# A change to a kernel

A Trainium2 kernel in raw Bass. Each change is traced through the code before it is run; then its result is given, and at the end why.

## The inputs

From the reference program:

~~~python
kernel_name = 'mk_hybrid_d2_jaxref_r8_728a81'
~~~

The reference program's inputs, by name, type and shape:

~~~text
L0_attn_a_x: float32 [2, 1024, 128]
L0_attn_a_W_qkv: float32 [128, 384]
L0_attn_a_b_qkv: float32 [384]
L0_attn_a_A_qkv: float32 [128, 8]
L0_attn_a_B_qkv: float32 [8, 384]
L0_attn_a_W_proj: float32 [128, 128]
L0_attn_a_b_proj: float32 [128]
L0_attn_a_A_proj: float32 [128, 8]
L0_attn_a_B_proj: float32 [8, 128]
L0_attn_b_w_attn: float32 [384, 128]
L0_attn_b_b_attn: float32 [384]
L0_attn_b_w_proj: float32 [128, 128]
L0_attn_b_b_proj: float32 [128]
L0_ffn_W_r: float32 [128, 128]
L0_ffn_W_k: float32 [128, 128]
L0_ffn_W_v: float32 [128, 128]
L0_ffn_mu_r: float32 [128]
L0_ffn_mu_k: float32 [128]
L1_attn_a_W_in: float32 [192, 128]
L1_attn_a_W_gate: float32 [192, 128]
L1_attn_a_conv_w: float32 [192, 1, 4]
L1_attn_a_conv_b: float32 [192]
L1_attn_a_W_out: float32 [128, 192]
L1_attn_a_rg_in_w: float32 [192, 192]
L1_attn_a_rg_in_b: float32 [192]
L1_attn_a_rg_gate_w: float32 [192, 192]
L1_attn_a_rg_gate_b: float32 [192]
L1_attn_a_forget_lambda: float32 [192]
L1_attn_a_mlp_gate_w: float32 [192, 128]
L1_attn_a_mlp_up_w: float32 [192, 128]
L1_attn_a_mlp_down_w: float32 [128, 192]
L1_attn_a_norm1_w: float32 [128]
L1_attn_a_norm2_w: float32 [128]
L1_attn_b_Wq: float32 [128, 128]
L1_attn_b_bq: float32 [128]
L1_attn_b_Wk: float32 [128, 128]
L1_attn_b_bk: float32 [128]
L1_attn_b_Wv: float32 [128, 128]
L1_attn_b_bv: float32 [128]
L1_attn_b_Wo: float32 [128, 128]
L1_attn_b_bo: float32 [128]
L1_ffn_Wqkv: float32 [6, 128, 3072]
L1_ffn_q_scale: float32 [6, 64]
L1_ffn_k_scale: float32 [6, 64]
L1_ffn_Wo: float32 [6, 1024, 128]
L1_ffn_ln_g: float32 [6, 128]
L1_ffn_ln_b: float32 [6, 128]
L1_ffn_W1: float32 [6, 128, 682]
L1_ffn_b1: float32 [6, 682]
L1_ffn_W2: float32 [6, 341, 128]
L1_ffn_b2: float32 [6, 128]
~~~

## The kernel

This version passes the check below. Parts that the changes do not touch are left out, as marked.

~~~python
from contextlib import ExitStack, contextmanager
import numpy as np
import concourse.bass as bass
from concourse import mybir
F32, F32R, BF16 = mybir.dt.float32, mybir.dt.float32r, mybir.dt.bfloat16
ACT = mybir.ActivationFunctionType
ALU = mybir.AluOpType
AX = mybir.AxisListType
B, N, C = 2, 1024, 128
TILES = B * N // 128
BT = N // 128
PAD = 32
XW = PAD + N + 32
# ... lines 14 to 16 left out
HEADS, HD = 16, 8
HGROUPS = B * HEADS // 4
PAIRS = 8
QC = 96
# ... lines 21 to 23 left out
INNER = 341
# ... lines 25 to 48 left out
    slot, first = i // 8 % 4, i % 32 == 0
# ... lines 50 to 63 left out
    scale = (base[None, :] ** power[:, None]).astype(np.float32)
    scale = np.concatenate([scale, scale], -1)
# ... lines 66 to 73 left out
def build(nc, I, out):
    ctx = ExitStack()
    def sb(name, shape, dt=F32):
# ... lines 77 to 83 left out
    def stage(*names):
        sems = [sem(n) for n in names]
        with nc.Block() as block:
            yield (block, *sems)
        numbers = sorted(s.num for s in sems)
        while numbers:
            n = next((n for n in range(1, len(numbers)) if numbers[n] != numbers[0] + n), len(numbers))
            nc.gpsimd.sem_clear(range(numbers[0], numbers[0] + n))
            numbers = numbers[n:]
        nc.all_engine_barrier()
    def linker(eng, s):
        count = [0]
# ... lines 96 to 101 left out
    PS = ctx.enter_context(nc.psum_tensor("PS", [128, 8, 512], F32))
# ... lines 103 to 105 left out
        at = size = 0
    arena = XT = wbuf = causal_kq = causal_qk = None
    def cut(n, at=None):
        if at is not None:
            Cut.at = at
        a = arena[:, Cut.at:Cut.at + n]
        Cut.at += n
        assert Cut.at <= Cut.size, Cut.at
        return a
    ident = sb("ident", [128, 128])
    ident_b = sb("ident_b", [128, 128], BF16)
    ones = sb("ones", [128, 128])
    consts = sb("consts", [128, 4])
    eps_ap, rms_eps, ln256 = (consts[:, n:n + 1] for n in range(3))
    stats = sb("stats", [128, TILES, 6])
# ... lines 121 to 127 stand in the diff
        Room.uses += 1
        with ExitStack() as room:
            wbuf = room.enter_context(nc.sbuf_tensor(f"wbuf_{Room.uses}", [128, 2080], F32))
# ... lines 131 to 220 left out
    def channel_mix():
        w_r, w_k, w_v = (wbuf[:, 128 * n:128 * n + 128] for n in range(3))
# ... lines 223 to 231 left out
        with stage("mixed", "made", "kmm", "kact", "kdone", "rmm", "vmm", "rdone", "vlink") as (
# ... lines 233 to 265 left out
            def _(pe):
# ... lines 267 to 279 left out
                for k in range(4):
# ... lines 281 to 283 left out
                    for t in range(4):
                        last = nc.tensor.matmul(PS[:, 4 + k % 2, 128 * t:128 * t + 128], ka[:, 512 * k + 128 * t:512 * k + 128 * t + 128],
                                                w_v, start=True, stop=True)
                    last.then_inc(vmm, 1)
    def full_attention(kind):
        with workspace(18000) as room:
            attend(kind, room)
    def attend(kind, room):
        causal = kind == "causal"
        lora = kind == "lora"
# ... lines 294 to 300 stand in the diff
        neg_max = [cut(8).bitcast(BF16) for _ in range(2)]
        rden = cut(16)
        nothing = cut(64).bitcast(BF16)
# ... lines 304 to 306 left out
        high = [rounded(f"high{m}", [128, 512]) for m in range(2)]
# ... lines 308 to 334 left out
        def first_query(hf, kt):
            return 128 * (kt - 4 * hf) if causal and kt >= 4 * hf else 0
        steps = [(hf, kt) for hf in range(2) for kt in range(8) if not causal or kt < 4 * hf + 4]
        STEPS = len(steps)
        ALL = HGROUPS * STEPS
# ... lines 340 to 351 left out
        def last_step(half):
            return half // 2 * STEPS + (second if half % 2 == 0 else STEPS) - 1
# ... lines 354 to 368 left out
        number = {name: n for n, name in enumerate(order)}
# ... lines 370 to 372 left out
        with stage("delta", "weights", "spread_made", "grouped", "b_spread", "biases", "full", "free4", "free5", "free7", "made_first", "made", "preset", "vb_ready",
# ... lines 374 to 377 left out
            def need(eng, s, value):
                if value > 0:
                    eng.wait_ge(s, value)
            def filled(eng, *name):
                n = number[name]
                eng.wait_ge(full, n + 1)
                return PS[:, RING[n % 3], :], free[n % 3]
            def taken(eng, *name):
                n = number[name]
                eng.wait_ge(free[n % 3], n // 3 + 1)
# ... lines 388 to 426 left out
            def _(pe):
# ... lines 428 to 455 left out
                def scores(u):
# ... lines 457 to 461 left out
                    masked, first_q = causal and kt >= 4 * hf, first_query(hf, kt)
                    q, k = operand["q"][i % 3], operand["k"][i % 3]
                    for h in range(2):
                        at = 32 * (2 * (u % 2) + h)
# ... lines 466 to 470 left out
                def mask_scores(u):
                    hf, kt = steps[u // 2 % STEPS]
                    if causal and kt >= 4 * hf:
                        first_q = first_query(hf, kt)
                        for h in range(2):
# ... lines 476 to 498 stand in the diff
                            piece(name[1], name[2])
                            continue
                        if name[0] == "rows":
# ... lines 502 to 522 left out
                for t in range(START, ALL + 3):
                    for slot, (g, couple) in enumerate(couples_at(t)):
# ... lines 525 to 530 left out
                        if couple:
                            mask_maximum(g, couple)
                        if 0 <= t < ALL:
# ... lines 534 to 540 stand in the diff
                def evacuate(g, f):
                    n, half = PIECES[f]
                    c = 4 * (n == "k") + g % 4
# ... lines 544 to 548 left out
                    bank, bank_free = filled(act, "piece", g, f)
# ... lines 550 to 552 left out
                def rows(half):
                    bank, bank_free = filled(act, "rows", half)
                    need(act, rows_in, 64 * (half - 1))
                    nc.scalar.copy(max_rows[half % 2][:, :], bank[0:16, 0:128]).then_inc(bank_free, 1)
                def out_half(half):
                    act.wait_ge(pv_done, last_step(half) + 1)
                    if half >= 2:
                        act.wait_ge(full, number["out", half - 2] + 1)
                    nc.scalar.copy(OT[half % 2], PS[:, 6, :]).then_inc(o_ev, 1)
# ... lines 562 to 570 stand in the diff
                for t in range(START, ALL + 3):
                    for half in range(2 * HGROUPS):
                        if last_step(half) + 2 == t:
# ... lines 574 to 677 left out
    def rg_lru():
# ... lines 679 to 684 left out
        at = [0]
# ... lines 686 to 703 left out
        for m, p, n, lo in PLACES:
# ... lines 705 to 723 left out
        number = {name: n for n, name in enumerate(order)}
# ... lines 725 to 728 left out
        with stage(*names) as (block, full, free0, free1, free2, free3, free4, free5, free6, free7, padded, alink, dlink, sp_y, sq1, rs1, h_ready,
# ... lines 730 to 732 left out
            def filled(eng, *name):
                n = number[name]
                eng.wait_ge(full, n + 1)
                return PS[:, n % 8, :], free[n % 8]
# ... lines 737 to 889 left out
            def _(dve):
# ... lines 891 to 960 left out
                for k in MAINS:
                    bank, _ = filled(dve, "y", k)
                    xs = x_tok[:, 4 * k:4 * k + 4, :].rearrange("p t c -> p (t c)")
                    nc.vector.tensor_tensor(xs, bank, xs, ALU.add)
    def window_layers():
        room = ExitStack()
# ... lines 967 to 976 stand in the diff
        kT = [own(f"kT{m}", [128, XW]) for m in range(2)]
        qT = [own(f"qT{m}", [128, QW]) for m in range(2)]
        kT_b = [own(f"kT_b{m}", [128, XW], BF16) for m in range(2)]
        qT_b = [own(f"qT_b{m}", [128, QW], BF16) for m in range(2)]
        V = [own(f"V{m}", [128, CHUNKS, 256]) for m in range(2)]
        oT = [own(f"oT{m}", [128, QW]) for m in range(2)]
        PT = [own(f"PT{m}", [128, 2, 3 * QC]) for m in range(2)]
        log_den = own("log_den", [128, 3 * QC])
# ... lines 985 to 995 stand in the diff
        R = own("R", [128, 2, QC], BF16)
        max_parts = [own(f"max_parts{g}", [128, 32], BF16) for g in range(2)]
        norms2 = [own(f"norms2_{m}", [128, 16]) for m in range(2)]
        inv_norm = [own(f"inv_norm{m}", [128, 16]) for m in range(2)]
# ... lines 1000 to 1006 stand in the diff
        GROUPS = (range(0, 5), range(5, 11))
        STEPS = ((0, (0, 1, 2)), (0, (3, 4)), (1, (5, 6, 7)), (1, (8, 9, 10)))
        def present(l, b, p):
# ... lines 1010 to 1014 left out
        def late_names(l, b, p, slot):
            a, bb, oo, yy, ff = present(l, b, p)
# ... lines 1017 to 1039 left out
        def fill(l, b, p, name):
            if isinstance(l, int):
                return IN_FIRST[b, p, name] if l == 0 else N0 + K * (DEPTH - 1) + IN_TAIL[b, p, name]
            return l * K + (N0 - K + IN_LAYER[b, p, name])
# ... lines 1044 to 1051 left out
        def need(eng, s, value):
            if not (isinstance(value, int) and value <= 0):
                eng.wait_ge(s, value)
# ... lines 1055 to 1063 left out
                position(DEPTH, 0, p)
        def item(l, b, p):
            return l * 16 + (8 * b + p)
# ... lines 1067 to 1084 stand in the diff
            def taken(eng, l, b, p, name):
                need(eng, free[bank_of(l, b, p, name)], before(l, b, p, name) + 1)
            def need_apart(eng, s, value):
                need(eng, s, value)
                if not isinstance(value, int):
                    eng.sem_inc(passed, 1)
            def taken_apart(eng, l, b, p, name):
                need_apart(eng, free[bank_of(l, b, p, name)], before(l, b, p, name) + 1)
# ... lines 1093 to 1101 stand in the diff
                        for dst, lo, at in ((scales, 0, 64 * n), (scales, 32, 64 * n + 32), (swapped, 32, 64 * n), (swapped, 0, 64 * n + 32)):
                            sp.dma_start(dst[:, at:at + 32], src[:, lo:lo + 32].broadcast_to([128, 32])).then_inc(scales_in, 16)
                def ff_weights(layer):
                    sp.dma_start(w1[:, :], I["L1_ffn_W1"][bass.ds(layer, 1), :, :].rearrange("o p n -> (o p) n")).then_inc(ff_in, 16)
                    for n, (lo, width) in enumerate(FF):
                        sp.dma_start(w2[0:width, n, :], I["L1_ffn_W2"][bass.ds(layer, 1), lo:lo + width, :].rearrange("o p n -> (o p) n")).then_inc(ff_in, 16)
                    sp.dma_start(ff_cols[:, :], I["ff_cols"][bass.ds(layer, 1), :, :].rearrange("o p n -> (o p) n")).then_inc(ff_in, 16)
# ... lines 1109 to 1115 stand in the diff
                        taken_apart(sp, l, b, 6, "Z1")
                        ff_weights(l)
                    if a and p % 2 == 1:
                        if yy:
                            need_apart(sp, full, fill(l, b, p, "Y1") + 1)
                        for m in range(2):
# ... lines 1122 to 1146 stand in the diff
                                v_weights(following, j - 2)
                qk_weights(0, 0)
                sp.dma_start(base_a[:, :, :], I["c_rot_a"].rearrange("p (t n) -> p t n", t=BT)).then_inc(bases_in, 16)
                sp.dma_start(base_b[:, :, :], I["c_rot_b"].rearrange("p (t n) -> p t n", t=BT)).then_inc(bases_in, 16)
                v_weights(0, 0)
# ... lines 1152 to 1160 stand in the diff
            @block.tensor
            def _(pe):
                def bank_for(l, b, p, name):
# ... lines 1164 to 1206 left out
                def values(r, s, pair):
                    chunks = STEPS[s][1]
                    need(pe, exp_done, r * 4 + (s + 1))
                    need(pe, o_done, r * 4 + s)
                    for i, c in enumerate(chunks):
                        for h in range(2):
                            at = 128 * (pair % 2) + 64 * h
                            nc.tensor.matmul(PS[64 * h:64 * h + 64, 6, QC * i:QC * i + QC], V[pair // 2 % 2][:, c, at:at + 64],
                                             PT[s % 2][:, h, QC * i:QC * i + QC], start=True, stop=True, tile_position=(0, 64 * h))
                    for h in range(2):
                        last = nc.tensor.matmul(PS[64 * h:64 * h + 64, 7, 0:QC * len(chunks)], ones[:, 0:64], PT[s % 2][:, h, 0:QC * len(chunks)],
                                                start=True, stop=True, tile_position=(0, 64 * h))
                    last.then_inc(pv_full, 1)
# ... lines 1220 to 1227 stand in the diff
                            else:
                                taken(pe, l, 0, 7, "X1")
# ... lines 1230 to 1238 stand in the diff
                    for g in range(2):
                        taken(pe, l, b, p, f"x{2 * g}")
                        taken(pe, l, b, p, f"x{2 * g + 1}")
                        last = nc.tensor.matmul(PS[96:128, 4, QC * g:QC * g + QC].rearrange("p (u n) -> p u n", u=2), max_parts[g][:, :],
                                                ident_b[:, :].rearrange("p (u n) -> p u n", u=2)[:, :, 0:48], start=True, stop=True,
                                                tile_position=(0, 96))
                    last.then_inc(max_turned, 1)
                def outputs(l, b, p, f):
# ... lines 1247 to 1254 left out
                    last.then_inc(full, 1)
                def late(l, b, p, slot):
                    it, phi = item(l, b, p), ff_index(l, b)
                    for name in late_names(l, b, p, slot):
                        kind, f = name[0], int(name[1])
                        if kind == "Y":
                            outputs(l, b, p, f)
# ... lines 1262 to 1273 stand in the diff
                            bank = bank_for(l, b, p, name)
                            lo = 0 if kind == "q" else 128
                            for j in range(4):
                                last = nc.tensor.transpose(bank[:, 128 * j:128 * j + 128], rot[:, 4 * f + j, lo:lo + 128], ident[:, :])
                            last.then_inc(full, 1)
                        elif kind == "N":
# ... lines 1280 to 1283 left out
                            last.then_inc(full, 1)
                        elif kind in "GA":
                            k, n = f // 3, f % 3
# ... lines 1287 to 1299 stand in the diff
                            else:
                                taken(pe, l, b, 6, "A5")
                            bank = bank_for(l, b, p, name)
                            for j in range(4):
                                lo = 512 * f + 128 * j
# ... lines 1305 to 1314 left out
                def position(l, b, p):
# ... lines 1316 to 1333 left out
                        scores(l, b, p, r, 0)
                    late(l, b, p, 1)
                    for s in range(3):
# ... lines 1337 to 1343 stand in the diff
                layers(pe, position, second_batch)
            @block.scalar
            def _(act):
                load_ln_exp()
                def bring_in(b):
                    tiles = slice(BT * b, BT * b + BT)
                    act.wait_ge(set_stat, 2 * BT * (b + 1))
                    nc.scalar.activation(rstd[:, tiles], moments[:, tiles, 1], ACT.Ln, bias=eps_ap).then_inc(set_lnv, 1)
                    act.wait_ge(set_lnv, b + 1)
# ... lines 1353 to 1362 stand in the diff
                    need(act, cross_done, item(l, b, p) * 4 + (2 * (i // 2) - 2))
                    bank, _ = filled(act, l, b, p, f"Q{i}")
                    nc.scalar.copy(raw[:, 2 * i:2 * i + 2, :].rearrange("p t n -> p (t n)"), bank).then_inc(raw_in, 1)
                def square(l, b, p, h):
                    it = item(l, b, p)
# ... lines 1368 to 1370 left out
                def inverse_norm(l, b, p, h):
                    it = item(l, b, p)
# ... lines 1373 to 1394 left out
                def late(l, b, p, slot):
# ... lines 1396 to 1401 left out
                    for name in late_names(l, b, p, slot):
                        kind, f = name[0], int(name[1])
# ... lines 1404 to 1407 left out
                        bank, bank_free = filled(act, l, b, p, name)
                        if kind == "V":
                            if isinstance(l, int) and l == 0 and (b, p, f) == (0, 0, 0):
                                act.wait_ge(consts_made, 4)
                            n = min(2, CHUNKS - 2 * f)
                            nc.scalar.copy(V[(p + 1) // 2 % 2][:, 2 * f:2 * f + n, :].rearrange("p c n -> p (c n)"), bank[:, 0:256 * n]).then_inc(bank_free, 1)
                        elif kind == "K":
                            nc.scalar.copy(kT[p % 2][:, PAD + 512 * f:PAD + 512 * f + 512], bank).then_inc(bank_free, 1)
# ... lines 1416 to 1423 stand in the diff
                            width = FF[n][1]
                            nc.scalar.activation(gated[n][0:width, 512 * k:512 * k + 512], bank[0:width, :], ACT.Gelu,
                                                 bias=ff_cols[0:width, 3 + n:4 + n]).then_inc(bank_free, 1)
# ... lines 1427 to 1435 stand in the diff
                    if a:
                        raw_copy(l, b, p, 0)
                        raw_copy(l, b, p, 1)
# ... lines 1439 to 1460 left out
                            inverse_norm(l, b, p, 1)
                        late(l, b, p, s + 2)
                bring_in(0)
# ... lines 1464 to 1479 stand in the diff
                    need(pool, add_done, it * 2 + (h - 1))
                    src = raw[:, 4 * h:4 * h + 4, :].rearrange("p t (w h d) -> p (t w) h d", w=2, h=2)
                    dst = cross[h][:, :].rearrange("p (c h d) -> p c h d", c=8, h=2)
                    tab = tab_b[:, 4 * h:4 * h + 4, :].rearrange("p t (w d) -> p (t w) d", d=64)
                    for o, other in ((0, 32), (32, 0)):
                        nc.gpsimd.tensor_tensor(dst[:, :, :, o:o + 32], src[:, :, :, other:other + 32],
                                                tab[:, :, o:o + 32].unsqueeze(2).broadcast_to([128, 8, 2, 32]), ALU.mult).then_inc(cross_done, 1)
                def cast(l, b, p, h):
                    taken_apart(pool, l, b, p, f"K{h}")
                    lo = PAD + 512 * h
                    nc.gpsimd.tensor_copy(kT_b[p % 2][:, lo:lo + 512], kT[p % 2][:, lo:lo + 512]).then_inc(cast_done, 1)
                    taken_apart(pool, l, b, p, f"q{h}")
                    lo = 512 * h
# ... lines 1493 to 1499 stand in the diff
                                                ALU.mult).then_inc(tab_b_made, 1)
                        need(pool, tab_b_made, l + 1)
# ... lines 1502 to 1539 stand in the diff
                        nc.gpsimd.memset(k[:, PAD + N:XW], 0.0).then_inc(zeroed, 1)
# ... lines 1541 to 1547 stand in the diff
                pool.wait_ge(loaded, 32)
                nc.gpsimd.tensor_copy(E[:, :, :].rearrange("p e n -> p (e n)"), st_E).then_inc(consts_made, 1)
                nc.gpsimd.tensor_copy(block_mask[:, :, :].rearrange("p c n -> p (c n)"), st_mask).then_inc(consts_made, 1)
                pool.wait_ge(bases_in, 32)
                layers(pool, position, lambda: None)
            @block.vector
            def _(dve):
                def maxima(l, b, p, g):
                    r, n = item(l, b, p) - 1, len(GROUPS[g])
                    found = max_parts[g][:, 0:12].rearrange("p (h c) -> p h c", h=2)[:, :, 0:n]
                    for h in range(2):
                        bank, bank_free = filled(dve, l, b, p, f"x{2 * g + h}")
# ... lines 1560 to 1579 left out
                def normalise(l, b, p, h):
                    it = item(l, b, p)
# ... lines 1582 to 1585 left out
                def quotients(r, s, par):
                    chunks = STEPS[s][1]
                    lo, n = QC * chunks[0], QC * len(chunks)
                    need(dve, den_done, r * 4 + (s + 1))
                    nc.vector.tensor_tensor(oT[par][:, lo:lo + n], PS[:, 6, 0:n], rec_den[s % 2][:, 0:n], ALU.mult).then_inc(o_done, 1)
                def add_to_x(l, b, p, name, tile):
                    bank, bank_free = filled(dve, l, b, p, name)
                    x = x_run[:, tile:tile + 4, :].rearrange("p t c -> p (t c)")
                    nc.vector.tensor_tensor(x, bank, x, ALU.add).then_inc(bank_free, 1)
# ... lines 1595 to 1603 stand in the diff
                            nc.vector.bn_aggr(moments[:, t, :], stats[:, t, :]).then_inc(stat, 1)
# ... lines 1605 to 1611 stand in the diff
                        if kind == "A":
                            k, n = f // 3, f % 3
                            width = FF[n][1]
                            bank, bank_free = filled(dve, l, b, p, name)
                            u = gated[n][0:width, 512 * k:512 * k + 512]
                            nc.vector.scalar_tensor_tensor(u, bank[0:width, :], ff_cols[0:width, n:n + 1], u, ALU.add, ALU.mult).then_inc(bank_free, 1)
                        elif kind == "Y":
                            add_to_x(l, b, p, name, BT * (b if p >= 2 else 1 - b) + 4 * f)
                        elif kind == "Z":
# ... lines 1621 to 1632 stand in the diff
                    if a and b == 0 and p == 0:
                        need(dve, scales_in, l * 128 + 128)
                        nc.vector.tensor_tensor(tab_a[:, :, :], base_a[:, :, :], scales[:, :].unsqueeze(1).broadcast_to([128, BT, 128]),
                                                ALU.mult).then_inc(tab_a_made, 1)
# ... lines 1637 to 1666 left out
                def bring_in(b):
                    for t in range(BT * b, BT * b + BT):
                        nc.vector.bn_stats(stats[:, t, :], x_tok[:, t, :]).then_inc(set_stat, 1)
                    for t in range(BT * b, BT * b + BT):
                        dve.wait_ge(set_stat, 2 * BT * b + t % BT + 1)
                        nc.vector.bn_aggr(moments[:, t, :], stats[:, t, :]).then_inc(set_stat, 1)
                    dve.wait_ge(set_rs, b + 1)
# ... lines 1674 to 1684 stand in the diff
                bring_in(0)
                dve.wait_ge(bases_in, 32)
                layers(dve, position, second_batch)
# ... lines 1688 to 1730 left out
        parts = a.reshape(*a.shape[:-1], -1, 4, HD)
# ... lines 1732 to 1743 left out
    for n, (lo, width) in enumerate(chunks):
# ... lines 1745 to 1756 left out
    I = {name: nc.dram_tensor("in_" + name, a.shape, mybir.dt.from_np(a.dtype), kind="ExternalInput").ap() for name, a in arrays.items()}
# ... lines 1758 to 1761 left out
~~~

## The check

Each version is built for the chip and then run in the instruction-level simulator with its race detector on. The run must end, and the outputs must be finite and agree with the reference within bounds. A version can fail by a data race, a semaphore race, a deadlock, NaN or inf, wrong values, a read of memory that it has not written, or a refusal by the build. The simulator fills memory that was never written with NaN and refuses most reads of bytes that still belong to an earlier tile. The race detector takes semaphore waits and drains, with what follows from them, as order. Queue order serves between TensorE's matmuls and transposes, except in the row-tile case below; on another engine it does not order a compute instruction's write after an earlier compute instruction's read, whatever the distance. It also counts as data races, when nothing orders them, two engines on one PSUM bank and 32-partition quadrant, reads included; two matmuls from different row tiles of one tiling mode into one bank and quadrant; and two Pool instructions in which different Q7 cores both read or both write the same 16 partitions, the cores being counted from each operand's start partition. A wait on an engine's compute instruction covers its earlier compute instructions. Most reads of SBUF or PSUM bytes last written under another tensor's name are refused, padding included.

## Change 1, to the kernel above

~~~diff
--- before.py
+++ after.py
@@ -121,7 +121,6 @@
     moments = sb("moments", [128, TILES, 2])
     rstd = sb("rstd", [128, TILES])
     x_run = sb("x_run", [128, TILES, C])
-    PRODUCTS = ((0, 0), (0, 1), (1, 0))
     @contextmanager
     def general_room():
         nonlocal XT, wbuf, causal_kq, causal_qk
@@ -294,7 +293,7 @@
         def rounded(name, shape):
             return room.enter_context(nc.sbuf_tensor(f"{name}_{Room.uses}", shape, F32R))
         VB = [cut(BT * 128, 0 if m == 0 else None).rearrange("p (t h d) -> p t h d", t=BT, h=4) for m in range(2)]
-        PT = [cut(2 * 512) for m in range(4)]
+        PT = [cut(2 * 512) for m in range(6)]
         OT = [cut(512) for m in range(2)]
         o_tok = cut(HGROUPS * BT * 32).rearrange("p (i t n) -> p i t n", i=HGROUPS, t=BT)
         maxima = cut(64).rearrange("p (h q k) -> p h q k", h=4, q=8)
@@ -476,23 +475,26 @@
                             last = nc.tensor.matmul(PS[:, 2 * (u % 2) + h, first_q:first_q + 128], ident_b[:, :], causal_kq[:, :], start=False, stop=True,
                                                     skip_group_check=True)
                         last.then_inc(st_full, 1)
-                def values(t):
+                def values(t, part):
                     i, (hf, kt) = t // STEPS, steps[t % STEPS]
-                    first_q = first_query(hf, kt)
-                    pe.wait_ge(exp_done, 2 * t + 2)
-                    if kt == 0:
-                        need(pe, o_ev, 2 * i + hf)
-                    if t % STEPS == 0:
-                        pe.wait_ge(vb_ready, i + 1)
+                    lo, hi = max(first_query(hf, kt), 256 * part), 256 * part + 256
+                    if part == 0:
+                        pe.wait_ge(exp_done, 2 * t + 2)
+                        if kt == 0:
+                            need(pe, o_ev, 2 * i + hf)
+                        if t % STEPS == 0:
+                            pe.wait_ge(vb_ready, i + 1)
                     if causal and kt > 0:
-                        for _ in range(2):
-                            nc.tensor.matmul(PS[:, 6, :].rearrange("p (a n) -> p a n", a=4), nothing, nothing.unsqueeze(1).broadcast_to([128, 4, 128]),
-                                             start=False, stop=False, skip_group_check=True)
-                    for hh in range(4):
-                        last = nc.tensor.matmul(PS[32 * hh:32 * hh + 32, 6, first_q:512], VB[i % 2][:, kt, hh, :],
-                                                PT[(2 * t + hh // 2) % 4][:, 512 * (hh % 2) + first_q:512 * (hh % 2) + 512],
-                                                start=kt == 0, stop=t == last_step(2 * i + hf), tile_position=(0, 32 * hh))
-                    last.then_inc(pv_done, 1)
+                        nc.tensor.matmul(PS[:, 6, :].rearrange("p (a n) -> p a n", a=4), nothing, nothing.unsqueeze(1).broadcast_to([128, 4, 128]),
+                                         start=False, stop=False, skip_group_check=True)
+                    if lo < hi:
+                        for hh in range(4):
+                            last = nc.tensor.matmul(PS[32 * hh:32 * hh + 32, 6, lo:hi], VB[i % 2][:, kt, hh, :],
+                                                    PT[(2 * t + hh // 2) % 6][:, 512 * (hh % 2) + lo:512 * (hh % 2) + hi],
+                                                    start=kt == 0 and part == 0, stop=t == last_step(2 * i + hf), tile_position=(0, 32 * hh),
+                                                    skip_group_check=True)
+                    if part == 1:
+                        last.then_inc(pv_done, 1)
                 def fills(t, slot):
                     for name in late(t, slot):
                         if name[0] == "piece":
@@ -534,7 +536,9 @@
                             mask_scores(2 * t + slot)
                         fills(t, slot)
                         if slot == 1 and 0 < t <= ALL:
-                            values(t - 1)
+                            values(t - 1, 0)
+                        if slot == 0 and 1 < t <= ALL + 1:
+                            values(t - 2, 1)
             @block.scalar
             def _(act):
                 load_ln_exp()
@@ -562,9 +566,9 @@
                 def exponentials(u):
                     t = u // 2
                     act.wait_ge(st_full, u + 1)
-                    need(act, pv_done, t - 1)
+                    need(act, pv_done, t - 2)
                     first_q = first_query(*steps[t % STEPS])
-                    nc.scalar.activation(PT[u % 4].rearrange("p (a n) -> p a n", a=2)[:, :, first_q:512], PS[:, 2 * (u % 2):2 * (u % 2) + 2, first_q:512],
+                    nc.scalar.activation(PT[u % 6].rearrange("p (a n) -> p a n", a=2)[:, :, first_q:512], PS[:, 2 * (u % 2):2 * (u % 2) + 2, first_q:512],
                                          ACT.Exp).then_inc(exp_done, 1)
                 for f in range(4):
                     evacuate(0, f)
@@ -967,10 +971,8 @@
         Room.uses += 1
         def own(name, shape, dt=F32):
             return room.enter_context(nc.sbuf_tensor(f"{name}_{Room.uses}", shape, dt))
-        x_parts = [[own(f"x_{name}{b}", [128, XW], F32R) for name in ("high", "low")] for b in range(B)]
-        w_qk, w_v, w_o = own("w_qk", [128, 256]), own("w_v", [128, 2, 128]), [own(f"w_o{m}", [128, C]) for m in range(2)]
-        wqk_parts = [own(f"w_qk_{name}", [128, 256], F32R) for name in ("high", "low")]
-        wv_parts = [own(f"w_v_{name}", [128, 256], F32R) for name in ("high", "low")]
+        x_turned = [own(f"x_turned{b}", [128, XW]) for b in range(B)]
+        w_qk, w_v, w_o = ([own(f"{name}{m}", shape) for m in range(2)] for name, shape in (("w_qk", [128, 256]), ("w_v", [128, 2, 128]), ("w_o", [128, C])))
         raw, rot = own("raw", [128, BT, 256]), own("rot", [128, BT, 256])
         cross = [own(f"cross{m}", [128, 1024]) for m in range(2)]
         squares = own("squares", [128, 1024])
@@ -985,11 +987,10 @@
         rec_den = [own(f"rec_den{m}", [128, 3 * QC]) for m in range(2)]
         base_a, base_b, tab_a, tab_b = (own(name, [128, BT, 128]) for name in ("base_a", "base_b", "tab_a", "tab_b"))
         scales, swapped = own("scales", [128, 128]), own("swapped", [128, 128])
-        xs = own("xs", [128, BT, C])
-        n_parts = [own(f"n_{name}", [128, N], F32R) for name in ("high", "low")]
+        xs, staged = own("xs", [128, 2, BT, C // 2]), own("staged", [128, BT, C // 2])
+        nT = own("nT", [128, N])
         gated = [own(f"gated{n}", [128, N]) for n in range(3)]
         w1, w2 = own("w1", [128, 2 * INNER]), own("w2", [128, 3, C])
-        w1_parts = [own(f"w1_{name}", [128, 2 * INNER], F32R) for name in ("high", "low")]
         ff_cols, b2_row = own("ff_cols", [128, 8]), own("b2_row", [128, C])
         E = own("E", [128, 14, 128], BF16)
         block_mask = own("block_mask", [128, 7, KB], BF16)
@@ -1000,7 +1001,6 @@
         floors = own("floors", [128, 2])
         st_E, st_mask = (V[m][:, :, :].rearrange("p c n -> p (c n)")[:, 0:n] for m, n in ((0, 14 * 128), (1, 7 * KB)))
         normed_tok = gated[0][:, :].rearrange("p (t c) -> p t c", t=BT)
-        nT = gated[1]
         def shifted_columns(part, f):
             lo = PAD + 512 * f
             return part[0:64, lo:lo + 512], part[64:128, lo + 1:lo + 513 - f]
@@ -1067,18 +1067,18 @@
         def ff_index(l, b):
             return l * 2 + (b - 1)
         FF = [(0, 128), (128, 128), (256, INNER - 256)]
-        with stage("full", "free0", "free1", "free2", "free3", "max_turned", "rows_made", "wqk_in", "wqk_split", "wv_in", "wv_split", "wo_in", "scales_in", "tab_a_made", "tab_b_made",
+        with stage("full", "free0", "free1", "free2", "free3", "max_turned", "rows_made", "wqk_in", "wv_in", "wo_in", "scales_in", "tab_a_made", "tab_b_made",
                    "st_full", "exp_done", "pv_full", "ln_done", "den_done", "o_done",
                    "raw_in", "sq_done", "red_done", "bounded", "ln2_done", "rn_ready", "cross_done", "add_done", "rot_done", "cast_done",
-                   "ff_in", "w1_split", "xs_in", "b2_added", "stat", "lnv", "rs", "normed", "nl_done", "xh_in", "passed",
-                   "bases_in", "loaded", "zeroed", "consts_made", "set_stat", "set_lnv", "set_rs", "set_normed", "set_turned", "set_high", "set_low") as (
-                block, full, free0, free1, free2, free3, max_turned, rows_made, wqk_in, wqk_split, wv_in, wv_split, wo_in, scales_in, tab_a_made, tab_b_made,
+                   "ff_in", "staged_in", "xs_in", "b2_added", "stat", "lnv", "rs", "normed", "passed",
+                   "bases_in", "loaded", "zeroed", "consts_made", "set_stat", "set_lnv", "set_rs", "set_normed", "set_turned", "set_in") as (
+                block, full, free0, free1, free2, free3, max_turned, rows_made, wqk_in, wv_in, wo_in, scales_in, tab_a_made, tab_b_made,
                 st_full, exp_done, pv_full, ln_done, den_done, o_done,
                 raw_in, sq_done, red_done, bounded, ln2_done, rn_ready, cross_done, add_done, rot_done, cast_done,
-                ff_in, w1_split, xs_in, b2_added, stat, lnv, rs, normed, nl_done, xh_in, passed,
-                bases_in, loaded, zeroed, consts_made, set_stat, set_lnv, set_rs, set_normed, set_turned, set_high, set_low):
+                ff_in, staged_in, xs_in, b2_added, stat, lnv, rs, normed, passed,
+                bases_in, loaded, zeroed, consts_made, set_stat, set_lnv, set_rs, set_normed, set_turned, set_in):
             free = (free0, free1, free2, free3)
-            X_ZEROED, ZEROED = 10, 26
+            X_ZEROED, ZEROED = 6, 22
             def filled(eng, l, b, p, name):
                 need(eng, full, fill(l, b, p, name) + 1)
                 return PS[:, bank_of(l, b, p, name), :], free[bank_of(l, b, p, name)]
@@ -1093,9 +1093,9 @@
             @block.sync
             def _(sp):
                 def qk_weights(layer, p):
-                    sp.dma_start(w_qk[:, :], I["w_pairs"][bass.ds(layer * PAIRS + p, 1), :, 0:256].rearrange("o p n -> (o p) n")).then_inc(wqk_in, 16)
+                    sp.dma_start(w_qk[p % 2][:, :], I["w_pairs"][bass.ds(layer * PAIRS + p, 1), :, 0:256].rearrange("o p n -> (o p) n")).then_inc(wqk_in, 16)
                 def v_weights(layer, j):
-                    sp.dma_start(w_v[:, :, :], I["w_pairs"][bass.ds(layer * PAIRS + 2 * j, 2), :, 256:384].rearrange("o p n -> p o n")).then_inc(wv_in, 16)
+                    sp.dma_start(w_v[j % 2][:, :, :], I["w_pairs"][bass.ds(layer * PAIRS + 2 * j, 2), :, 256:384].rearrange("o p n -> p o n")).then_inc(wv_in, 16)
                 def scale_rows(layer):
                     for n, name in enumerate(("L1_ffn_q_scale", "L1_ffn_k_scale")):
                         src = I[name][bass.ds(layer, 1), :]
@@ -1109,7 +1109,6 @@
                     sp.dma_start(b2_row[:, :], I["L1_ffn_b2"][bass.ds(layer, 1), :].broadcast_to([128, C])).then_inc(ff_in, 16)
                 def position(l, b, p):
                     a, bb, oo, yy, ff = present(l, b, p)
-                    it = item(l, b, p)
                     following = l if b == 0 or not a else (l + 1) % DEPTH if isinstance(l, int) else sp.snap((l + 1) % DEPTH)
                     if ff and p == 7 and b == 0:
                         taken_apart(sp, l, b, 6, "Z0")
@@ -1122,25 +1121,22 @@
                             src = I["w_out_pairs"][bass.ds(l * PAIRS + (p - 1 + m), 1), :, :]
                             sp.dma_start(w_o[m][:, :], src.rearrange("o p n -> (o p) n")).then_inc(wo_in, 16)
                     if ff and p == 1:
-                        taken_apart(sp, l, b, 1, "Y0")
-                        taken(sp, l, b, 1, "Y1")
-                        src = x_run[:, BT * (1 - b):BT * (1 - b) + BT, :]
-                        sp.dma_start(xs[:, :, 0:64], src[:, :, 0:64]).then_inc(xs_in, 16)
-                        sp.dma_start(xs[1:128, :, 64:128], src[0:127, :, 64:128]).then_inc(xs_in, 16)
-                        sp.dma_start(xs[0:1, 1:BT, 64:128], src[127:128, 0:BT - 1, 64:128]).then_inc(xs_in, 16)
+                        need(sp, staged_in, ff_index(l, b) * 2 + 2)
+                        sp.dma_start(xs[1:128, 1, :, :], staged[0:127, :, :]).then_inc(xs_in, 16)
+                        sp.dma_start(xs[0:1, 1, 1:BT, :], staged[127:128, 0:BT - 1, :]).then_inc(xs_in, 16)
                     if a:
                         if b == 1 and p == 1:
                             need(sp, tab_a_made, l + 1)
                             need(sp, tab_b_made, l + 1)
                             scale_rows(following)
-                        need_apart(sp, wqk_split, it * 2 + 4)
+                        need_apart(sp, full, fill(l, b, p, "Q3") + 1)
                         if p < 6:
                             qk_weights(l, p + 2)
                         else:
                             qk_weights(following, p - 6)
                         if p % 2 == 0:
                             j = p // 2
-                            need(sp, wv_split, ff_index(l, b) * 8 + (8 + 2 * j + 4))
+                            need(sp, full, fill(l, b, p, "V5") + 1)
                             if j < 2:
                                 v_weights(l, j + 2)
                             else:
@@ -1152,9 +1148,7 @@
                 scale_rows(0)
                 sp.dma_start(st_E, I["c_E"]).then_inc(loaded, 16)
                 sp.dma_start(st_mask, I["c_blocks"]).then_inc(loaded, 16)
-                sp.wait_ge(wqk_split, 2)
                 qk_weights(0, 1)
-                sp.wait_ge(wv_split, 2)
                 v_weights(0, 1)
                 ff_weights(0)
                 layers(sp, position, lambda: None)
@@ -1220,8 +1214,8 @@
                 def query_keys(l, b, p, i):
                     if i == 0:
                         if isinstance(l, int) and l == 0 and p == 0:
-                            pe.wait_ge(set_low, 4 * b + 4)
-                        need(pe, wqk_split, item(l, b, p) * 2 + 2)
+                            pe.wait_ge(set_in, 2 * b + 2)
+                        need(pe, wqk_in, item(l, b, p) * 16 + 16)
                         if p == 0 and not isinstance(l, int):
                             if b == 0:
                                 taken(pe, l - 1, 1, 7, "X1")
@@ -1230,9 +1224,8 @@
                     bank = bank_for(l, b, p, f"Q{i}")
                     for j in range(2):
                         t = 2 * i + j
-                        for n, (m, w) in enumerate(PRODUCTS):
-                            last = nc.tensor.matmul(bank[:, 256 * j:256 * j + 256], x_parts[b][m][:, PAD + 128 * t:PAD + 128 * t + 128], wqk_parts[w][:, :],
-                                                    start=n == 0, stop=n == 2)
+                        last = nc.tensor.matmul(bank[:, 256 * j:256 * j + 256], x_turned[b][:, PAD + 128 * t:PAD + 128 * t + 128], w_qk[p % 2][:, :],
+                                                start=True, stop=True)
                     last.then_inc(full, 1)
                 def max_rows(l, b, p):
                     need(pe, exp_done, (item(l, b, p) - 1) * 4)
@@ -1262,12 +1255,11 @@
                         elif kind == "V":
                             j = (p + 1) // 2
                             if f == 0:
-                                need(pe, wv_split, phi * 8 + (8 + 2 * j + 2))
+                                need(pe, wv_in, phi * 64 + (64 + 16 * j + 16))
                             bank = bank_for(l, b, p, name)
                             for c in range(2 * f, min(2 * f + 2, CHUNKS)):
-                                for n, (m, w) in enumerate(PRODUCTS):
-                                    last = nc.tensor.matmul(bank[:, 256 * (c % 2):256 * (c % 2) + 256], x_parts[b][m][:, QC * c:QC * c + 128], wv_parts[w][:, :],
-                                                            start=n == 0, stop=n == 2)
+                                last = nc.tensor.matmul(bank[:, 256 * (c % 2):256 * (c % 2) + 256], x_turned[b][:, QC * c:QC * c + 128],
+                                                        w_v[j % 2][:, :, :].rearrange("p o n -> p (o n)"), start=True, stop=True)
                             last.then_inc(full, 1)
                         elif kind in "Kq":
                             need(pe, rot_done, it * 2 + (f + 1))
@@ -1287,13 +1279,10 @@
                             lo, width = FF[n]
                             at = INNER + lo if kind == "G" else lo
                             if kind == "G" and n == 0:
-                                need(pe, nl_done, phi * 2 + (k + 1))
-                                need(pe, w1_split, (l + b) * 2)
+                                taken(pe, l, b, 3, f"N{k}")
+                                need(pe, ff_in, (l + b) * 96)
                             bank = bank_for(l, b, p, name)
-                            for m, (w, x) in enumerate(PRODUCTS):
-                                last = nc.tensor.matmul(bank[0:width, :], w1_parts[w][:, at:at + width], n_parts[x][:, 512 * k:512 * k + 512],
-                                                        start=m == 0, stop=m == 2)
-                            last.then_inc(full, 1)
+                            nc.tensor.matmul(bank[0:width, :], w1[:, at:at + width], nT[:, 512 * k:512 * k + 512], start=True, stop=True).then_inc(full, 1)
                         elif kind == "Z":
                             if f == 0:
                                 taken(pe, l, b, 5, "A2")
@@ -1337,7 +1326,7 @@
                         if bb:
                             scores(l, b, p, r, s + 1)
                             if isinstance(l, int) and l == 0 and (b, p) == (0, 1) and s == 0:
-                                pe.wait_ge(set_low, 8)
+                                pe.wait_ge(set_in, 4)
                             values(r, s, (p + 7) % 8)
                         late(l, b, p, s + 2)
                 turn_in(0)
@@ -1353,10 +1342,10 @@
                     nc.scalar.activation(rstd[:, tiles], rstd[:, tiles], ACT.Exp, scale=-0.5).then_inc(set_rs, 1)
                     act.wait_ge(zeroed, ZEROED if b else X_ZEROED)
                     for k in range(2 * b, 2 * b + 2):
-                        own_token, next_token = shifted_columns(x_parts[b][0], k % 2)
+                        own_token, next_token = shifted_columns(x_turned[b], k % 2)
                         act.wait_ge(set_turned, k + 1)
                         nc.scalar.copy(own_token, PS[0:64, 4 + k, :])
-                        nc.scalar.copy(next_token, PS[64:128, 4 + k, 0:512 - k % 2]).then_inc(set_high, 1)
+                        nc.scalar.copy(next_token, PS[64:128, 4 + k, 0:512 - k % 2]).then_inc(set_in, 1)
                 def second_batch():
                     bring_in(1)
                 def raw_copy(l, b, p, i):
@@ -1416,8 +1405,7 @@
                         elif kind == "q":
                             nc.scalar.copy(qT[p % 2][:, 512 * f:512 * f + 512], bank).then_inc(bank_free, 1)
                         elif kind == "N":
-                            nc.scalar.activation(nT[:, 512 * f:512 * f + 512], bank, ACT.Identity, scale=ff_cols[:, 6:7], bias=ff_cols[:, 7:8])
-                            nc.scalar.activation(n_parts[0][:, 512 * f:512 * f + 512], bank, ACT.Identity, scale=ff_cols[:, 6:7],
+                            nc.scalar.activation(nT[:, 512 * f:512 * f + 512], bank, ACT.Identity, scale=ff_cols[:, 6:7],
                                                  bias=ff_cols[:, 7:8]).then_inc(bank_free, 1)
                         elif kind == "G":
                             k, n = f // 3, f % 3
@@ -1427,9 +1415,9 @@
                             if f == 5:
                                 load_ln_exp()
                         elif kind == "X":
-                            own_token, next_token = shifted_columns(x_parts[1 - b][0], f)
+                            own_token, next_token = shifted_columns(x_turned[1 - b], f)
                             nc.scalar.copy(own_token, bank[0:64, :])
-                            nc.scalar.copy(next_token, bank[64:128, 0:512 - f]).then_inc(xh_in, 1)
+                            nc.scalar.copy(next_token, bank[64:128, 0:512 - f]).then_inc(bank_free, 1)
                 def position(l, b, p):
                     a, bb, oo, yy, ff = present(l, b, p)
                     r = item(l, b, p) - 1
@@ -1464,16 +1452,6 @@
                 layers(act, position, second_batch)
             @block.gpsimd
             def _(pool):
-                def split(parts, w, loaded, count, done, number):
-                    need(pool, loaded, count)
-                    nc.gpsimd.tensor_tensor(parts[0][:, :].rearrange("p (i n) -> p i n", i=2), w.rearrange("p (i n) -> p i n", i=2),
-                                            ones[:, :].unsqueeze(1).broadcast_to([128, 2, 128]), ALU.mult).then_inc(done, 1)
-                    need(pool, done, number * 2 + 1)
-                    nc.gpsimd.tensor_tensor(parts[1][:, :], w, parts[0][:, :], ALU.subtract).then_inc(done, 1)
-                def split_qk(number):
-                    split(wqk_parts, w_qk[:, :], wqk_in, number * 16 + 16, wqk_split, number)
-                def split_v(number):
-                    split(wv_parts, w_v[:, :, :].rearrange("p o n -> p (o n)"), wv_in, number * 16 + 16, wv_split, number)
                 def cross_terms(l, b, p, h):
                     it = item(l, b, p)
                     need(pool, raw_in, it * 4 + (2 * h + 2))
@@ -1493,7 +1471,7 @@
                     nc.gpsimd.tensor_copy(qT_b[p % 2][:, lo:lo + 512], qT[p % 2][:, lo:lo + 512]).then_inc(cast_done, 1)
                 def position(l, b, p):
                     a, bb, oo, yy, ff = present(l, b, p)
-                    it, phi = item(l, b, p), ff_index(l, b)
+                    phi = ff_index(l, b)
                     if a and b == 0 and p == 0:
                         need(pool, scales_in, l * 128 + 128)
                         nc.gpsimd.tensor_tensor(tab_b[:, :, :], base_b[:, :, :], swapped[:, :].unsqueeze(1).broadcast_to([128, BT, 128]),
@@ -1502,38 +1480,25 @@
                     if a:
                         cross_terms(l, b, p, 0)
                         cross_terms(l, b, p, 1)
-                        need(pool, full, fill(l, b, p, "Q3") + 1)
-                        split_qk(it + 1)
+                    if ff and p == 1:
+                        taken_apart(pool, l, b, 1, "Y0")
+                        taken_apart(pool, l, b, 1, "Y1")
+                        src = x_run[:, BT * (1 - b):BT * (1 - b) + BT, :]
+                        nc.gpsimd.tensor_copy(xs[:, 0, :, :], src[:, :, 0:64]).then_inc(staged_in, 1)
+                        nc.gpsimd.tensor_copy(staged[:, :, :], src[:, :, 64:128]).then_inc(staged_in, 1)
                     if a:
                         cast(l, b, p, 0)
                         cast(l, b, p, 1)
-                    if ff and p == 3:
-                        for f in range(2):
-                            taken(pool, l, b, p, f"N{f}")
-                            nc.gpsimd.tensor_tensor(n_parts[1][:, 512 * f:512 * f + 512], nT[:, 512 * f:512 * f + 512], n_parts[0][:, 512 * f:512 * f + 512],
-                                                    ALU.subtract).then_inc(nl_done, 1)
-                    if a:
-                        if p % 2 == 0:
-                            need(pool, full, fill(l, b, p, "V5") + 1)
-                            split_v(phi * 4 + (4 + p // 2 + 1))
-                    if a and b == 1 and p == 0:
-                        need_apart(pool, ff_in, l * 96 + 96)
-                        nc.gpsimd.tensor_copy(w1_parts[0][:, :], w1[:, :]).then_inc(w1_split, 1)
-                        need(pool, w1_split, l * 2 + 1)
-                        nc.gpsimd.tensor_tensor(w1_parts[1][:, :], w1[:, :], w1_parts[0][:, :], ALU.subtract).then_inc(w1_split, 1)
                     if ff and p == 2:
                         need(pool, ff_in, (l + b) * 96)
-                        need(pool, xs_in, phi * 48 + 48)
+                        need(pool, staged_in, phi * 2 + 2)
                         x = x_run[:, BT * (1 - b):BT * (1 - b) + BT, :]
                         nc.gpsimd.tensor_tensor(x, x, b2_row[:, :].unsqueeze(1).broadcast_to([128, BT, C]), ALU.add).then_inc(b2_added, 1)
                 nc.gpsimd.memset(floors[:, 0:1], -1e-24).then_inc(zeroed, 1)
                 nc.gpsimd.memset(floors[:, 1:2], 65536e-24).then_inc(zeroed, 1)
                 for b in range(B):
-                    for part in x_parts[b]:
-                        nc.gpsimd.memset(part[:, 0:PAD + 1].bitcast(F32), 0.0).then_inc(zeroed, 1)
-                        nc.gpsimd.memset(part[:, PAD + N:XW].bitcast(F32), 0.0).then_inc(zeroed, 1)
-                split_qk(0)
-                split_v(0)
+                    nc.gpsimd.memset(x_turned[b][:, 0:PAD + 1], 0.0).then_inc(zeroed, 1)
+                    nc.gpsimd.memset(x_turned[b][:, PAD + N:XW], 0.0).then_inc(zeroed, 1)
                 for m in range(2):
                     for k in (kT[m], kT_b[m]):
                         nc.gpsimd.memset(k[:, 0:PAD], 0.0).then_inc(zeroed, 1)
@@ -1541,7 +1506,7 @@
                     for z in (qT[m][:, N:QW], qT_b[m][:, N:QW], max_parts[m][:, :]):
                         nc.gpsimd.memset(z, 0.0).then_inc(zeroed, 1)
                 nc.gpsimd.memset(R[:, :, :], 0.0).then_inc(zeroed, 1)
-                nc.gpsimd.memset(xs[0:1, 0, 64:128], 0.0).then_inc(zeroed, 1)
+                nc.gpsimd.memset(xs[0:1, 1, 0, :], 0.0).then_inc(zeroed, 1)
                 pool.wait_ge(zeroed, ZEROED)
                 for g in range(2):
                     nc.gpsimd.tensor_copy(R[0:QC, g, :], ident_b[0:QC, 0:QC]).then_inc(consts_made, 1)
@@ -1595,9 +1560,9 @@
                 def late(l, b, p, slot):
                     phi, ff = ff_index(l, b), present(l, b, p)[4]
                     if ff and p == 2 and slot == 2:
-                        need(dve, xs_in, phi * 48 + 48)
+                        need(dve, xs_in, phi * 32 + 32)
                         for t in range(BT):
-                            nc.vector.bn_stats(stats[:, t, :], xs[:, t, :]).then_inc(stat, 1)
+                            nc.vector.bn_stats(stats[:, t, :], xs[:, :, t, :]).then_inc(stat, 1)
                     if ff and p == 2 and slot == 3:
                         need_apart(dve, stat, phi * 16 + 8)
                         for t in range(BT):
@@ -1605,7 +1570,7 @@
                     if ff and p == 3 and slot in (1, 2):
                         need(dve, rs, phi + 1)
                         for t in range(4 * slot - 4, 4 * slot):
-                            nc.vector.tensor_scalar(normed_tok[:, t, :], xs[:, t, :], moments[:, t, 0:1], rstd[:, t:t + 1],
+                            nc.vector.tensor_scalar(normed_tok[:, t, :].rearrange("p (h e) -> p h e", h=2), xs[:, :, t, :], moments[:, t, 0:1], rstd[:, t:t + 1],
                                                     ALU.subtract, ALU.mult).then_inc(normed, 1)
                     for name in late_names(l, b, p, slot):
                         kind, f = name[0], int(name[1])
@@ -1621,12 +1586,6 @@
                             if f == 0:
                                 need(dve, b2_added, phi + 1)
                             add_to_x(l, b, p, name, BT * (1 - b) + 4 * f)
-                        elif kind == "X":
-                            need(dve, xh_in, phi * 2 + (f + 1))
-                            bank, bank_free = filled(dve, l, b, p, name)
-                            high, low = (shifted_columns(part, f) for part in x_parts[1 - b])
-                            nc.vector.tensor_tensor(low[0], bank[0:64, :], high[0], ALU.subtract)
-                            nc.vector.tensor_tensor(low[1], bank[64:128, 0:512 - f], high[1], ALU.subtract).then_inc(bank_free, 1)
                 def position(l, b, p):
                     a, bb, oo, yy, ff = present(l, b, p)
                     r = item(l, b, p) - 1
@@ -1674,11 +1633,6 @@
                     for t in range(BT * b, BT * b + BT):
                         nc.vector.tensor_scalar(x_run[:, t, :], x_tok[:, t, :], moments[:, t, 0:1], rstd[:, t:t + 1],
                                                 ALU.subtract, ALU.mult).then_inc(set_normed, 1)
-                    for k in range(2 * b, 2 * b + 2):
-                        high, low = (shifted_columns(part, k % 2) for part in x_parts[b])
-                        dve.wait_ge(set_high, k + 1)
-                        nc.vector.tensor_tensor(low[0], PS[0:64, 4 + k, :], high[0], ALU.subtract).then_inc(set_low, 1)
-                        nc.vector.tensor_tensor(low[1], PS[64:128, 4 + k, 0:512 - k % 2], high[1], ALU.subtract).then_inc(set_low, 1)
                 def second_batch():
                     bring_in(1)
                     dve.wait_ge(zeroed, ZEROED)
~~~

### Trace

1. Hunks in order.
 - `PRODUCTS` is removed.
 - attend: `PT` goes from 4 to 6 cuts. `values(t, part)` is split into column halves of bank 6, with `pv_done` raised on part 1. The `exponentials` wait becomes `t - 2`.
 - window buffers: `x_turned`, double `w_qk`/`w_v`/`w_o`, `xs` as [128, 2, BT, 64], `staged` and its own `nT`.
 - stage semaphores: `wqk_split`, `wv_split`, `w1_split`, `nl_done`, `xh_in`, `set_high` and `set_low` go; `staged_in` and `set_in` come. `X_ZEROED, ZEROED = 6, 22`.
 - SP: double-buffered weight loads, waits on `full`, two xs DMAs, and two prologue waits removed.
 - PE: single fp32 matmuls; waits on `wqk_in`, `wv_in`, `ff_in`, `N{k}`, `set_in`.
 - ACT: copies into `x_turned`, writes `nT`, X raises `bank_free`.
 - Pool: the splits go, and staging copies come at p == 1.
 - DVE: `xs[:, :, t, :]` operands; the X and low parts go.

2. `values` order. PE at t=1 slot 1 runs (0, part 0). At t=2 slot 0 it runs (0, part 1), and at slot 1 (1, part 0). The last is t=ALL+1 slot 0 with (ALL-1, part 1), inside `range(START, ALL + 3)`. Is bank 6 accumulated correctly when only part 0 of kt 0 has start? `start=kt == 0 and part == 0` clears the bits over the bank and quadrant. Part 1 with start False then finds clear bits in columns 256..511 and overwrites, as the Trainium skill's PSUM page states for flag 0x0. The zero matmul with `nothing` runs only at kt > 0, after both halves are written.

3. Causal edges: kt = 4*hf+2 gives first_q 256, so part 0 has lo = hi = 256 and is skipped. kt = 4*hf+3 gives 384..512 in part 1. Part 1 is never empty, so `last` always exists for `pv_done`.

4. PT reuse: u and u-6 share a slot, so step t overwrites step t-3. `need(act, pv_done, t - 2)` means steps 0..t-3 are finished. Part 1 needs no fresh wait, because part 0 of the same step waited for `exp_done` 2t+2 on the same queue. `out_half` waits for `last_step(half) + 1`, which PE gives at iteration last_step+2 slot 0. Part 0 of the next half comes in slot 1 and waits for `o_ev`, so the two meet in the right order. The fills that precede it are partly left out. PT adds 8 KiB inside the arena; its full total cannot be formed.

5. Zero counts: floors 2 + 4 x_turned memsets = 6. Each m gives 4 for kT/kT_b and 3 others, so 14 in all; R and xs add 2. The total is 22, which matches both constants. Columns: f=0 writes next-token 33..544, f=1 writes 545..1055. The memsets cover 0..32 and 1056 up. `x_turned` is therefore fully written, under its own name.

6. `set_in`: one increment per k, so 2 after batch 0 and 4 after batch 1. `set_in, 2 * b + 2` and `set_in, 4` match. The turned tiles in banks 4 to 7 are now read by ACT only, and the increment sits on the second copy, which covers the first.

7. Staging. Pool copies x_run to `xs[:, 0]` and `staged` after Y0 and Y1. SP waits for `ff_index * 2 + 2`, two DMAs give 32, and DVE waits for `phi * 32 + 32`. DVE sees the Pool half through SP's wait. Next round Pool overwrites xs: DVE's Y0 release comes after its reads of the earlier xs, so `taken_apart` orders it. The b2 add waits for `staged_in`, which covers Pool's own reads of x_run. Blocking Pool before `cast` at p == 1 holds up K/q copies that only a later position uses (r = item - 1). The new bn_stats operand has free dims [2, 64]; the Trainium skill does not say how that instruction counts over two free dims, so this stays a small risk.

8. N and G: PE waits for `N{k}` released by ACT after writing `nT`. `(l + b) * 96` is the sum of all six ff DMAs. The reload follows `taken_apart(sp, l, b, 6, "Z0")`, after the readers of w1. This is ordered.

9. Weight buffers. `qk_weights(l, p + 2)` writes `w_qk[p % 2]` after `full` for Q3 of p, so PE's reads of that half are over. `v_weights(l, j + 2)` follows V5 likewise. Buffer reuse is clean.

10. Weight arrival. The removed `sp.wait_ge(wqk_split, 2)` and `sp.wait_ge(wv_split, 2)` also kept one load at a time on each semaphore. Now SP issues `qk_weights(0, 0)` (`wqk_in` += 16), some other loads, then `qk_weights(0, 1)` (`wqk_in` += 16), with no wait between. PE's first `need(pe, wqk_in, 0 * 16 + 16)` asks for 16. Can the second load supply it?

11. The Trainium skill's DMA page says completion is not FIFO per issuing engine, and that with two DMAs in flight on one semaphore a wait for 16·(k+1) can pass before DMA k has landed. One semaphore per in-flight slot is what it asks for. Both loads here are on SP and wqk_in, so value 16 may come from the load of `w_qk[1]` while `w_qk[0]` is in flight. Does any other edge order them? The SP prologue from `qk_weights(0, 0)` to `ff_weights(0)` holds only dma_starts. PE's other first wait, `set_in` 2, comes from ACT and says nothing of wqk_in.

12. The same holds in the loop. After Q3 of item 0, SP issues load 2 while load 1 need not have landed; PE's wait for 32 at item 1 can be met by load 2's increments. The before code waited for `wqk_split, it * 2 + 4`, meaning load it+1 had been consumed, before issuing it+2. For `wv_in`, `v_weights(0, 0)` and `v_weights(0, 1)` are both in flight against a wait of 16. By contrast `xs_in`, `scales_in` and `ff_in` are waited for at the full total of what is in flight.

13. Weighing: the ambiguous `wqk_in` wait is present on every schedule as a missing order and is met at the first projection. The bn_stats shape is only a possibility. If the detector took same-queue DMAs as ordered, the rest would probably run correctly. The forecast is a semaphore race on `wqk_in`, with `wv_in` of the same kind behind it.

Verdict before the run: it fails with a semaphore race (chance of passing: 36 in 100).

### Result

The version failed with a semaphore race.

~~~text
SemaphoreRace: PE (I-13662) waits for semaphore $170 wqk_in >= 16, which can be met by SP (I-13170) (incremented it to 16) and also by SP (I-13184) (incremented it to 32): on hardware the wait may pass after either.
~~~

## Trying a fix

Steps 10 and 11 found it: I-13170 and I-13184 are the prologue loads `qk_weights(0, 0)` and `qk_weights(0, 1)`, and PE's I-13662 is the first `wqk_in` wait for 16. Step 12 covers `wv_in`. Each buffer half needs its own semaphore and its own count.

~~~diff
--- before.py
+++ after.py
@@ -1068,10 +1068,10 @@
             return l * 2 + (b - 1)
         FF = [(0, 128), (128, 128), (256, INNER - 256)]
-        with stage("full", "free0", "free1", "free2", "free3", "max_turned", "rows_made", "wqk_in", "wv_in", "wo_in", "scales_in", "tab_a_made", "tab_b_made",
+        with stage("full", "free0", "free1", "free2", "free3", "max_turned", "rows_made", "wqk_in0", "wqk_in1", "wv_in0", "wv_in1", "wo_in", "scales_in", "tab_a_made", "tab_b_made",
                    "st_full", "exp_done", "pv_full", "ln_done", "den_done", "o_done",
                    "raw_in", "sq_done", "red_done", "bounded", "ln2_done", "rn_ready", "cross_done", "add_done", "rot_done", "cast_done",
                    "ff_in", "staged_in", "xs_in", "b2_added", "stat", "lnv", "rs", "normed", "passed",
                    "bases_in", "loaded", "zeroed", "consts_made", "set_stat", "set_lnv", "set_rs", "set_normed", "set_turned", "set_in") as (
-                block, full, free0, free1, free2, free3, max_turned, rows_made, wqk_in, wv_in, wo_in, scales_in, tab_a_made, tab_b_made,
+                block, full, free0, free1, free2, free3, max_turned, rows_made, wqk_in0, wqk_in1, wv_in0, wv_in1, wo_in, scales_in, tab_a_made, tab_b_made,
                 st_full, exp_done, pv_full, ln_done, den_done, o_done,
                 raw_in, sq_done, red_done, bounded, ln2_done, rn_ready, cross_done, add_done, rot_done, cast_done,
@@ -1079,4 +1079,5 @@
                 bases_in, loaded, zeroed, consts_made, set_stat, set_lnv, set_rs, set_normed, set_turned, set_in):
             free = (free0, free1, free2, free3)
+            wqk_in, wv_in = (wqk_in0, wqk_in1), (wv_in0, wv_in1)
             X_ZEROED, ZEROED = 6, 22
             def filled(eng, l, b, p, name):
@@ -1094,7 +1095,7 @@
             def _(sp):
                 def qk_weights(layer, p):
-                    sp.dma_start(w_qk[p % 2][:, :], I["w_pairs"][bass.ds(layer * PAIRS + p, 1), :, 0:256].rearrange("o p n -> (o p) n")).then_inc(wqk_in, 16)
+                    sp.dma_start(w_qk[p % 2][:, :], I["w_pairs"][bass.ds(layer * PAIRS + p, 1), :, 0:256].rearrange("o p n -> (o p) n")).then_inc(wqk_in[p % 2], 16)
                 def v_weights(layer, j):
-                    sp.dma_start(w_v[j % 2][:, :, :], I["w_pairs"][bass.ds(layer * PAIRS + 2 * j, 2), :, 256:384].rearrange("o p n -> p o n")).then_inc(wv_in, 16)
+                    sp.dma_start(w_v[j % 2][:, :, :], I["w_pairs"][bass.ds(layer * PAIRS + 2 * j, 2), :, 256:384].rearrange("o p n -> p o n")).then_inc(wv_in[j % 2], 16)
                 def scale_rows(layer):
                     for n, name in enumerate(("L1_ffn_q_scale", "L1_ffn_k_scale")):
@@ -1216,5 +1217,5 @@
                         if isinstance(l, int) and l == 0 and p == 0:
                             pe.wait_ge(set_in, 2 * b + 2)
-                        need(pe, wqk_in, item(l, b, p) * 16 + 16)
+                        need(pe, wqk_in[p % 2], l * 128 + (64 * b + 16 * (p // 2) + 16))
                         if p == 0 and not isinstance(l, int):
                             if b == 0:
@@ -1256,5 +1257,5 @@
                             j = (p + 1) // 2
                             if f == 0:
-                                need(pe, wv_in, phi * 64 + (64 + 16 * j + 16))
+                                need(pe, wv_in[j % 2], phi * 32 + (32 + 16 * (j // 2) + 16))
                             bank = bank_for(l, b, p, name)
                             for c in range(2 * f, min(2 * f + 2, CHUNKS)):
~~~

Each semaphore now has one load in flight: the next load into a half follows SP's wait on `full` for Q3 or V5, hence PE's wait for the previous one. Counts are 64 per batch for each `wqk_in` half and 32 for each `wv_in` half. Two more semaphores stay below the seven removed against two added. Hidden faults in the large change remain the main risk: left-out waits, the three-dimensional `bn_stats` operand and unawaited last loads. Chance of passing: 66 in 100.

The patched version passed the check.

The pass confirms that separate `wqk_in` and `wv_in` semaphores cure the fault in the simulator; it was not run on a chip. No wait is added and both buffers stay doubled, at the cost of two more semaphores. "needs its own" is too strong: a wait that keeps one load in flight would also serve. The `wv_in` hunk was not tested alone, and where the V fills of each buffer half fall rests on `late_names`, whose body is left out. The printed lines show no further place to mend.

## Why change 1 failed

The deciding rule comes from the Trainium skill's DMA page: completion is not FIFO per issuing engine, so a wait for part of what two loads in flight add to one semaphore may pass before the intended load has landed.

In the passing kernel, `sp.wait_ge(wqk_split, 2)` and, in the loop, `need_apart(sp, wqk_split, it * 2 + 4)` held back each load until the previous one had been split. A chip could be harmed: PE could multiply by weights that have not landed (not run).

The trace in hindsight. The forecast was right, and steps 10 and 11 decided it. Step 12's loop case agrees with the code: `it * 2 + 4` did mean that load it+1 had been split. Recounted: 22 zeroing increments, 96 per `ff_in` round, 32 per `xs_in` round, and the three-step PT reuse hold. The `wv_in` case is mended in the patched version by `wv_in[j % 2]`, though no run met it alone. That version leaves the `bn_stats` operand over `xs[:, :, t, :]` and the arena growth unchanged, so its pass settles the doubt of step 7 for the simulator only, and that of step 4 already at the build. Step 2's order rests partly on left-out fills, as step 4 says.

To carry over. When a change double-buffers a DMA target and drops the wait that kept one load in flight, check whether both halves' loads still increment one semaphore that a consumer waits on at a partial count; if they may be in flight together, give each slot its own semaphore, wait for the full total of the loads in flight, or keep a wait that allows only one load in flight.
